# A change to a kernel

A Trainium2 kernel in Tile for eight cores. Each change is traced through the code before it is run; then its result is given, and at the end why.

## The inputs

From the reference program:

~~~python
kernel_name = 'mk_prb_d2_jaxref_r8_4d9aff'
~~~

The reference program's inputs, by name, type and shape, before any split over the cores:

~~~text
L0_attn_x: bfloat16 [4, 1024, 256]
L0_attn_w_dq: bfloat16 [256, 96]
L0_attn_g_q: bfloat16 [96]
L0_attn_w_uq: bfloat16 [96, 3072]
L0_attn_w_dkv: bfloat16 [256, 64]
L0_attn_w_kr: bfloat16 [256, 64]
L0_attn_g_kv: bfloat16 [64]
L0_attn_w_uk: bfloat16 [64, 2048]
L0_attn_w_uv: bfloat16 [64, 2048]
L0_attn_w_o: bfloat16 [2048, 256]
L0_ffn_W0: bfloat16 [1024, 256]
L0_ffn_bias0: bfloat16 [1024]
L0_ffn_W1: bfloat16 [256, 1024]
L0_ffn_bias1: bfloat16 [256]
L1_attn_W_q: bfloat16 [256, 256]
L1_attn_W_kv: bfloat16 [256, 256]
L1_attn_W_o: bfloat16 [256, 256]
L1_ffn_gate_w: bfloat16 [256, 768]
L1_ffn_up_w: bfloat16 [256, 768]
L1_ffn_down_w: bfloat16 [768, 256]
L1_ffn_gate_scale: bfloat16 [768]
L1_ffn_up_scale: bfloat16 [768]
L1_ffn_down_scale: bfloat16 [256]
~~~

## The kernel

This version passes the check below.

~~~python
import numpy as np
import ml_dtypes
import concourse.bass as bass
from concourse.libnrt import PhysicalAddress, get_dma_mask_from_physical, logical_to_physical_core_id
from concourse import mybir
F = mybir.ActivationFunctionType
A = mybir.AluOpType
AX = mybir.AxisListType
BF = mybir.dt.bfloat16
F32 = mybir.dt.float32
NPBF = ml_dtypes.bfloat16
SCALE = 192.0 ** -0.5
ET = mybir.EngineType
PACK = [[0], [1], [7, 2], [3, 6], [5, 4]]
PITCH = 704
def _offsets():
    off = {}
    for g, js in enumerate(PACK):
        o = 0
        for j in js:
            off[j] = (g, o)
            o += 512 - 64 * j
    return off
OFF = _offsets()
def input_shard_spec():
    e = ("core_a", "core_b", "hbm")
    return {
        "L0_attn_x": (("core_a", "core_b"), None, None),
        "L0_attn_w_uq": (None, e),
        "L0_attn_w_uk": (None, e),
        "L0_attn_w_uv": (None, e),
        "L0_attn_w_o": (e, None),
        "L0_ffn_W0": (e, None),
        "L0_ffn_W1": (None, e),
        "L1_ffn_gate_w": (None, e),
        "L1_ffn_up_w": (None, e),
        "L1_ffn_down_w": (None, e),
        "L1_ffn_down_scale": (e,),
        "L1_ffn_gate_scale": (e,),
    }
def _consts():
    c = {}
    c["ident"] = np.eye(128, dtype=np.float32).astype(NPBF)
    m = np.zeros((2, 128, 64), np.float32)
    for r in range(2):
        m[r] = np.arange(128)[:, None] <= 64 * r + np.arange(64)[None, :]
    d = 64
    inv = 1.0 / 10000.0 ** (np.arange(0, d, 2, dtype=np.float32) / d)
    fr = np.outer(np.arange(1024, dtype=np.float32), inv)
    cos, sin = np.cos(fr), np.sin(fr)
    rk = np.concatenate([cos, cos, -sin, sin], axis=1)
    c["ropek"] = rk.reshape(8, 128, 128).transpose(1, 0, 2).reshape(128, 1024).astype(NPBF)
    C = np.concatenate([cos, cos], axis=1).T
    S = np.concatenate([-sin, sin], axis=1).T
    tq = np.zeros((2, 128, 2, 512), np.float32)
    for r in range(2):
        pos = (np.arange(8)[:, None] * 128 + r * 64 + np.arange(64)[None, :]).reshape(-1)
        tq[r, 0:64, 0] = C[:, pos]
        tq[r, 64:128, 0] = C[:, pos]
        tq[r, 0:64, 1] = S[:, pos]
        tq[r, 64:128, 1] = S[:, pos]
    c["byr"] = np.concatenate([tq.reshape(2, 128, 1024), m], axis=2).astype(NPBF)
    n = np.arange(16)
    R = np.zeros((16, 8))
    I = np.zeros((16, 8))
    R[:, 0] = 0.25
    I[:, 0] = 0.25 * (-1.0) ** n
    for k in range(1, 8):
        R[:, k] = np.sqrt(2) / 4 * np.cos(2 * np.pi * k * n / 16)
        I[:, k] = np.sqrt(2) / 4 * np.sin(2 * np.pi * k * n / 16)
    dft = np.zeros((128, 2, 8, 8))
    for h in range(8):
        dft[16 * h:16 * h + 16, 0, h] = R
        dft[16 * h:16 * h + 16, 1, h] = I
    HR = np.zeros((16, 8))
    HI = np.zeros((16, 8))
    HX = np.zeros((16, 8))
    HR[:, 0] = 1 / 16
    HI[:, 0] = (-1.0) ** n / 16
    for k in range(1, 8):
        t = 2 * np.pi * k * n / 16
        HR[:, k] = np.cos(t) / 16
        HI[:, k] = -np.cos(t) / 16
        HX[:, k] = np.sin(t) / 16
    idft = np.zeros((128, 3, 8, 8))
    for h in range(8):
        for i, H in enumerate((HR, HI, HX)):
            idft[16 * h:16 * h + 16, i, h] = H
    ind = np.zeros((128, 4, 8), np.float32)
    for t in range(4):
        ind[:64, t, 2 * t] = 1
        ind[64:, t, 2 * t + 1] = 1
    tri = np.arange(128)[None, :] >= np.arange(128)[:, None]
    c["misc"] = np.concatenate([dft.reshape(128, 128), idft.reshape(128, 192), ind.reshape(128, 32), tri, np.kron(np.eye(16), np.ones((8, 8)))], axis=1).astype(NPBF)
    sel = np.zeros((8, 8, 8, 8, 64), np.float32)
    for p in range(8):
        r = p & 1
        for j in range(8):
            for jp in range(8):
                if jp < 2 * (j // 2):
                    sel[p, p, jp, j] = 1
                if jp < j or (jp == j and r == 1):
                    sel[p, p ^ 1, jp, j] = 1
    sel = sel.reshape(8, 8, 2, 4, 512).transpose(0, 1, 3, 2, 4).reshape(8, 32, 1024)
    c["sel"] = sel.astype(NPBF)
    return c
def routes(logical, node):
    first = logical - logical % 8
    phys = [logical_to_physical_core_id(first + r, node, trn_type="TRN2") for r in range(8)]
    masks = [get_dma_mask_from_physical(p, phys[0]) for p in phys]
    return masks + [PhysicalAddress.from_phys(phys[0], node_id=node)], sum(bin(m).count("1") for m in masks)
def halves(mask):
    bits = [1 << e for e in range(16) if mask >> e & 1]
    n = len(bits) // 2
    return sum(bits[:n]), sum(bits[n:])
def kernel(tc, ins, outs):
    nc = tc.nc
    V, S_, T, G, SP = nc.vector, nc.scalar, nc.tensor, nc.gpsimd, nc.sync
    out = outs[0]
    cst = {k: nc.inline_tensor(v, name="c_" + k) for k, v in _consts().items()}
    i = lambda n: ins[n]
    pid = SP.partition_id()
    r = SP.snap(pid % 2, min_val=0, max_val=1)
    pidv = SP.snap(pid, min_val=0, max_val=7)
    rv = V.snap(V.partition_id() % 2, min_val=0, max_val=1)
    with tc.sbuf_pool(name="w", bufs=1) as w, tc.sbuf_pool(name="d", bufs=2) as dp, tc.psum_pool(name="ps", bufs=1) as ps:
        def wt(name, shape, dt=BF):
            return w.tile(shape, dt, name=name)
        def tmp(name, shape, dt=BF, bufs=2):
            return dp.tile(shape, dt, name=name, tag=name, bufs=bufs)
        def psS():
            return ps.tile([128, 2, 512], F32, name="psS", tag="S", bufs=2)
        def psO(shape):
            return ps.tile(shape, F32, name="psO", tag="O", bufs=2)
        def psM(shape=[128, 512]):
            return ps.tile(shape, F32, name="psM", tag="m", bufs=2)
        def psMb():
            return ps.tile([128, 1024], BF, name="psMb", tag="m", bufs=2)
        AW = wt("AW", [96, 8, 384])
        CW = wt("CW", [128, 8, 960])
        GU = wt("GU", [128, 4, 768])
        BS = [wt(f"BS{h}", [32, 256]) for h in range(2)]
        ALL = [wt(f"ALL{t}", [128, 4, 2, 256]) for t in range(4)]
        msched = tc.manual_schedule(engines={ET.PE, ET.Activation, ET.DVE, ET.Pool, ET.SP})
        msched.__enter__()
        XK = wt("XK", [128, 8, 256])
        xv = i("L0_attn_x")[0].rearrange("(j p) d -> p j d", p=128)
        wuq = wt("wuq", [96, 2, 192])
        wuk = wt("wuk", [64, 256])
        ident = wt("ident", [128, 128])
        wl = wt("wl", [128, 2, 224])
        rk = wt("rk", [128, 8, 128])
        SP.dma_start(out=XK[:, 0:4], in_=xv[:, 0:4])
        SP.dma_start(out=wuq[:].rearrange("l h c -> l (h c)"), in_=i("L0_attn_w_uq")[:, :])
        SP.dma_start(out=XK[:, 4:8], in_=xv[:, 4:8])
        S_.preload_act_table_set("natural_log_exp_and_others")
        S_.dma_start(out=ident[:], in_=cst["ident"][:, :])
        SP.dma_start(out=wuk[:], in_=i("L0_attn_w_uk")[:, :])
        for a, b, n in ((64, 128, "dkv"), (0, 64, "kr"), (128, 224, "dq")):
            SP.dma_start(out=wl[:, :, a:b], in_=i("L0_attn_w_" + n).rearrange("(k p) n -> p k n", p=128))
        SP.dma_start(out=rk[:].rearrange("p j d -> p (j d)"), in_=cst["ropek"][:, :])
        rows = wt("rows", [16, 128])
        V.memset(rows[:], 0.0)
        gkv = i("L0_attn_g_kv").rearrange("(o n) -> o n", o=1)
        G.dma_start(out=rows[0:1, 0:96], in_=i("L0_attn_g_q").rearrange("(o n) -> o n", o=1))
        G.dma_start(out=rows[1:2, 0:64], in_=gkv)
        G.dma_start(out=rows[1:2, 64:128], in_=gkv)
        G.dma_start(out=rows[2:10, :], in_=i("L0_ffn_bias0").rearrange("(n p) -> n p", p=128))
        G.dma_start(out=rows[10:16, :], in_=i("L1_ffn_up_scale").rearrange("(n p) -> n p", p=128))
        byr = wt("byr", [128, 1088])
        SP.dma_start(out=byr[:], in_=cst["byr"][bass.ds(r, 1)].rearrange("o p f -> (o p) f"))
        rq = byr[:, 0:1024].rearrange("p (a f) -> p a f", a=2)
        mask = byr[:, 1024:1088]
        w0 = wt("w0", [128, 256])
        SP.dma_start(out=w0[:], in_=i("L0_ffn_W0")[:, :])
        w1 = wt("w1", [128, 2, 128])
        SP.dma_start(out=w1[:], in_=i("L0_ffn_W1").rearrange("(k p) n -> p k n", p=128))
        wuv = wt("wuv", [64, 256])
        SP.dma_start(out=wuv[:], in_=i("L0_attn_w_uv")[:, :])
        wo = wt("wo", [128, 2, 256])
        SP.dma_start(out=wo[:], in_=i("L0_attn_w_o").rearrange("(h c) n -> c h n", c=128))
        gud = wt("gud", [128, 576])
        for q, n in enumerate(("gate", "up")):
            SP.dma_start(out=gud[:, 192 * q:192 * q + 192].rearrange("p (k n) -> p k n", k=2), in_=i(f"L1_ffn_{n}_w").rearrange("(k p) n -> p k n", p=128))
        SP.dma_start(out=gud[:, 384:576].rearrange("p (k n) -> p k n", k=6), in_=i("L1_ffn_down_w").rearrange("(k p) n -> p k n", p=128))
        dsc = wt("dsc", [128, 32])
        SP.dma_start(out=dsc[:], in_=i("L1_ffn_down_scale").rearrange("(o n) -> o n", o=1).broadcast_to([128, 32]))
        gsc = wt("gsc", [128, 96])
        SP.dma_start(out=gsc[:], in_=i("L1_ffn_gate_scale").rearrange("(o n) -> o n", o=1).broadcast_to([128, 96]))
        misc = wt("misc", [128, 608])
        SP.dma_start(out=misc[:], in_=cst["misc"][:, :])
        Wqk = wt("Wqk", [128, 3, 2, 256])
        for a, n in enumerate(("q", "kv", "o")):
            SP.dma_start(out=Wqk[:, a], in_=i("L1_attn_W_" + n).rearrange("(k p) n -> p k n", p=128))
        XO = wt("XO", [128, 4, 256])
        xov = i("L0_attn_x")[0].rearrange("(t s two c) d -> two s c t d", s=2, two=2, c=64)
        for s in range(2):
            SP.dma_start(out=XO[64 * s:64 * s + 64], in_=xov[bass.ds(r, 1), s].rearrange("o c t d -> (o c) t d"))
        b1 = wt("b1", [128, 256])
        SP.dma_start(out=b1[:], in_=i("L0_ffn_bias1").rearrange("(o n) -> o n", o=1).broadcast_to([128, 256]))
        sel = wt("sel", [32, 2, 512])
        SP.dma_start(out=sel[:].rearrange("p a f -> p (a f)"), in_=cst["sel"][bass.ds(pidv, 1)].rearrange("o p f -> (o p) f"))
        coll = tc.collective(replica_groups=[list(range(8))], shared_outs=[AW[:], CW[:], GU[:], BS[0][:], BS[1][:]] + [a[:] for a in ALL], sems=9)
        cc = coll.__enter__()
        def share(k, dst, src, pat):
            inc = cc.remote_dma_broadcast_einops(dst, src, remote_sem=cc.sems[k], repeat=pat)
            cc.wait_inc(cc.sems[k], inc, acquire=[dst])
        P = [wt(f"P{b}", [128, 5, 2, PITCH]) for b in range(2)]
        KV = wt("KV", [128, 8, 130])
        epsl = wt("epsl", [128, 2], F32)
        V.memset(epsl[:, 0:1], 1e-5)
        V.memset(epsl[:, 1:2], 1e-6)
        ones = wt("ones", [96, 96])
        V.memset(ones[:], 1.0)
        V.memset(KV[:, :, 128:129], 1.0)
        for b in range(2):
            V.memset(P[b][:, :, :, 0:64], 0.0)
        def rsqrt(dst, src, scale, eps, shape):
            t = tmp(f"ln{shape[1]}", shape, F32)
            if eps is None:
                S_.activation(t[:], src, F.Ln, scale=scale)
            else:
                S_.activation(t[:], src, F.Ln, scale=scale, bias=epsl[:, eps:eps + 1])
            S_.activation(dst, t[:], F.Exp, scale=-0.5)
        st = wt("st", [128, 8, 6], F32)
        mv = wt("mv", [128, 8, 2], F32)
        rs = wt("rs", [128, 8], F32)
        vec = wt("vec", [128, 16], F32)
        gk1 = wt("gk1", [128, 1], F32)
        xn = wt("xn", [128, 8, 256])
        xnT = wt("xnT", [128, 2, 1024])
        xoT = wt("xoT", [128, 2, 512])
        rkk = wt("rkk", [128, 8], F32)
        ssk = wt("ssk", [128, 8], F32)
        KT = wt("KT", [128, 1024])
        mineA = wt("mineA", [96, 384])
        uT = wt("uT", [128, 320])
        qlT = wt("qlT", [96, 512])
        lats = {}
        def stats(js):
            for j in js:
                V.bn_stats(st[:, j], XK[:, j])
        def aggr(js):
            for j in js:
                V.bn_aggr(mv[:, j], st[:, j])
        def normalise(E, js):
            for j in js:
                E.tensor_scalar(xn[:, j], XK[:, j], mv[:, j, 0:1], rs[:, j:j + 1], A.subtract, A.mult)
        def transp(h):
            if h == 0:
                pts = [psMb(), psMb()]
                ptv = [pts[k][:, 0:512] for k in range(2)]
            else:
                big = ps.tile([128, 2, 1024], BF, name="psSb", tag="S", bufs=2)
                ptv = [big[:, k, 0:512] for k in range(2)]
            for k in range(2):
                for j in range(4 * h, 4 * h + 4):
                    T.transpose(ptv[k][:, (j - 4 * h) * 128:(j - 4 * h) * 128 + 128], xn[:, j, k * 128:(k + 1) * 128], ident[:])
            for k in range(2):
                (S_.copy if k == 0 and h == 1 else V.tensor_copy)(xnT[:, k, 512 * h:512 * h + 512], ptv[k])
        def own(h):
            V.tensor_copy(xoT[:, :, 256 * h:256 * h + 256].rearrange("p k (j o c) -> p k j o c", j=4, o=1),
                          xnT[:, :, 512 * h:512 * h + 512].rearrange("p k (j two c) -> p k j two c", j=4, two=2)[:, :, :, bass.ds(rv, 1)])
        def latents(h):
            if h == 0:
                lats["t"] = psS()
            lats[h] = lats["t"][:, h]
            lv = lats[h].rearrange("p (j c) -> p j c", j=4)
            for jj in range(4):
                j = 4 * h + jj
                for k in range(2):
                    T.matmul(lv[:, jj], xnT[:, k, j * 128:(j + 1) * 128], wl[:, k, 0:128], start=(k == 0), stop=(k == 1))
        kt_ = {}
        def keysA(h):
            lv = lats[h].rearrange("p (j c) -> p j c", j=4)
            hs = slice(4 * h, 4 * h + 4)
            sq = tmp("sqk", [128, 4, 64])
            S_.activation(sq[:], lv[:, :, 64:128], F.Square)
            kt_[h] = (tmp("t1", [128, 4, 64]), tmp("t2", [128, 4, 64]))
            V.tensor_tensor(kt_[h][0][:], lv[:, :, 0:64], rk[:, hs, 0:64], A.mult)
            V.tensor_reduce(ssk[:, hs], sq[:], AX.X, A.add)
        def keysB(h):
            lv = lats[h].rearrange("p (j c) -> p j c", j=4)
            hs = slice(4 * h, 4 * h + 4)
            t1, t2 = kt_[h]
            rsqrt(rkk[:, hs], ssk[:, hs], 1.0 / 64, 1, [128, 4])
            V.tensor_tensor(t2[:, :, 0:32], lv[:, :, 32:64], rk[:, hs, 64:96], A.mult)
            V.tensor_tensor(t2[:, :, 32:64], lv[:, :, 0:32], rk[:, hs, 96:128], A.mult)
            V.tensor_tensor(KV[:, hs, 64:128], lv[:, :, 64:128], rkk[:, hs].unsqueeze(2).broadcast_to([128, 4, 64]), A.mult)
            V.tensor_tensor(KV[:, hs, 0:64], t1[:], t2[:], A.add)
        def keysT(h):
            pt = psMb()
            for jj in range(4):
                T.transpose(pt[:, jj * 128:(jj + 1) * 128], KV[:, 4 * h + jj, 0:128], ident[:])
            S_.activation(KT[:, 512 * h:512 * h + 512], pt[:, 0:512], F.Copy, scale=gk1[:])
        qls, qsqs = {}, {}
        def q_lat(h):
            qls[h] = psO([128, 512])
            for k in range(2):
                T.matmul(qls[h][0:96, 0:256], wl[:, k, 128:224], xoT[:, k, 256 * h:256 * h + 256], start=(k == 0), stop=(k == 1))
            qsqs[h] = tmp("qsq", [96, 256])
            S_.activation(qsqs[h][:], qls[h][0:96, 0:256], F.Square)
        rqqs = {}
        def q_rms(h):
            qs = psM() if h == 0 else psO([128, 512])
            T.matmul(qs[0:96, 0:256], ones[:], qsqs[h][:], start=True, stop=True)
            rqqs[h] = tmp("rqq", [96, 256], F32)
            S_.activation(rqqs[h][:], qs[0:96, 0:256], F.Ln, scale=1.0 / 96, bias=epsl[0:96, 1:2])
            S_.activation(rqqs[h][:], rqqs[h][:], F.Exp, scale=-0.5)
        def q_norm(h):
            V.scalar_tensor_tensor(qlT[:, 256 * h:256 * h + 256], qls[h][0:96, 0:256], vec[0:96, 0:1], rqqs[h][:], A.mult, A.mult)
        Q = wt("Q", [128, 8, 2, 512])
        oT = wt("oT", [128, 8, 512])
        rec = wt("rec", [128, 16, 4], F32)
        tt_ = {}
        def q_pe(p, c=slice(0, 512), E=None):
            t12 = tmp("t12", [128, 2, 512])
            prs = []
            for a in range(2):
                pr = psM()
                T.matmul(pr[:, 0:c.stop - c.start], AW[:, p, 128 * a:128 * a + 128], qlT[:, c], start=True, stop=True)
                prs.append(pr)
            for a in range(2):
                V.tensor_tensor(t12[:, a, c], prs[a][:, 0:c.stop - c.start], rq[:, a, c], A.mult)
            for hh in range(2):
                (E or G).tensor_tensor(Q[0:64, p, hh, c], t12[64 * hh:64 * hh + 64, 0, c], t12[64 * hh:64 * hh + 64, 1, c], A.add)
        def q_ab(p):
            ab = psM()
            T.matmul(ab[:], AW[:, p, 256:384], qlT[:], start=True, stop=True)
            S_.copy(Q[64:128, p, 0], ab[0:64])
            V.tensor_copy(Q[64:128, p, 1], ab[64:128])
        def q_ab_half(h):
            c = slice(256 * h, 256 * h + 256)
            ab = psM()
            T.matmul(ab[:, 0:256], AW[:, 0, 256:384], qlT[:, c], start=True, stop=True)
            for hh in range(2):
                S_.copy(Q[64:128, 0, hh, c], ab[64 * hh:64 * hh + 64, 0:256])
        def scores(p, g):
            Pb = P[p % 2]
            js = PACK[g]
            sp = psS()
            n = 0
            for j in js:
                N = 512 - 64 * j
                for hh in range(2):
                    T.matmul(sp[:, hh, n:n + N], KT[:, j * 128:(j + 1) * 128], Q[:, p, hh, 64 * j:512], start=True, stop=True)
                n += N
            S_.activation(Pb[:, g, :, 64:64 + n], sp[:, :, 0:n], F.Exp, scale=SCALE)
        def causal(p, g):
            Pb = P[p % 2]
            js = PACK[g]
            if len(js) == 1:
                v = Pb[:, g, :, 64:128]
                V.tensor_tensor(v, v, mask.unsqueeze(1).broadcast_to([128, 2, 64]), A.mult)
            else:
                d = 512 - 64 * js[0]
                v = Pb[:, g, :, 64:64 + 2 * d].rearrange("p h (b c) -> p h b c", b=2)[:, :, :, 0:64]
                V.tensor_tensor(v, v, mask.unsqueeze(1).unsqueeze(1).broadcast_to([128, 2, 2, 64]), A.mult)
        def pv(p, hh):
            Pb = P[p % 2]
            O = psO([128, 4, 65])
            for t in range(4):
                for j in range(2 * t + 2):
                    g, o = OFF[j]
                    c0 = 64 + o + 128 * t - 64 * j
                    T.matmul(O[:, t], Pb[:, g, hh, c0:c0 + 128], KV[:, j, 64:129], start=(j == 0), stop=(j == 2 * t + 1))
            if hh == 0:
                tt_[p] = tmp("ON", [128, 4, 128])
            rc = rec[:, 2 * p + hh]
            V.reciprocal(rc, O[:, :, 64])
            V.tensor_tensor(tt_[p][:, :, 64 * hh:64 * hh + 64], O[:, :, 0:64], rc.unsqueeze(2).broadcast_to([128, 4, 64]), A.mult)
        def o_T(p):
            pt = psMb()
            for t in range(4):
                T.transpose(pt[:, t * 128:(t + 1) * 128], tt_[p][:, t], ident[:])
            V.tensor_copy(oT[:, p], pt[:, 0:512])
        one = wt("one", [128, 1], F32)
        V.memset(one[:], 1.0)
        early = wt("early", [1, 1])
        V.tensor_copy(early[:], ones[0:1, bass.ds(rv, 1)])
        zero = wt("zero", [128, 512])
        V.memset(zero[:], 0.0)
        def warm(n, w_=512):
            z = ps.tile([128, 512], F32, name="psW", tag="O", bufs=2)
            for _ in range(n):
                T.matmul(z[:, 0:w_], zero[:, 0:128], zero[:, 0:w_], start=True, stop=True)
        def row_ok():
            ok = wt("ok", [128, 64], F32)
            rf = rec[:].rearrange("p a t -> p (a t)")
            V.tensor_scalar(ok[:], rf, 1e-30, None, A.is_ge)
            V.scalar_tensor_tensor(ok[:], rf, 1e30, ok[:], A.is_le, A.mult)
            cnt = wt("cnt", [128, 1], F32)
            V.tensor_reduce(cnt[:], ok[:], AX.X, A.add)
            return cnt
        def row_count(cnt):
            pc = psM()
            T.matmul(pc[0:1, 0:1], one[:], cnt[:], start=True, stop=True)
            good = wt("good", [1, 1], mybir.dt.int32)
            V.tensor_copy(good[:], pc[0:1, 0:1])
            return good
        def slow_attention():
            MB = P[1][:].rearrange("p g h c -> p (g h c)")[:, 1024:1536].bitcast(F32)
            V.memset(MB[0:64], 0.0)
            V.memset(MB[64:128], 1.0)
            pm = psM()
            T.matmul(pm[0:64, 0:128], mask, ident[:], start=True, stop=True)
            T.matmul(pm[64:128, 0:128], mask, ident[:], start=True, stop=True)
            V.tensor_copy(MB[0:64, 0:128], pm[0:64, 0:128])
            V.tensor_copy(MB[64:128, 128:256], pm[64:128, 0:128])
            V.tensor_scalar(MB, MB, 1.0, 1e30, A.subtract, A.mult)
            sp = psS()
            flat = [b[:].rearrange("p g h c -> p (g h c)") for b in P]
            with tc.For_i(0, 8) as p:
                on = tmp("ON", [128, 4, 128])
                for hh in range(2):
                    for t in range(4):
                        N = 256 * t + 256
                        spf = sp[:].rearrange("p a f -> p (a f)")
                        for a in range((N + 511) // 512):
                            w_ = min(512, N - 512 * a)
                            T.matmul(sp[:, a, 0:w_], Q[:, bass.ds(p, 1), hh, 128 * t:128 * t + 128].rearrange("p o c -> p (o c)"), KT[:, 512 * a:512 * a + w_], start=True, stop=True)
                        sS = flat[0][:, 0:2048].bitcast(F32)
                        if t:
                            V.tensor_copy(sS[:, 0:N - 256], spf[:, 0:N - 256])
                        V.tensor_tensor(sS[:, N - 256:N], spf[:, N - 256:N], MB, A.add)
                        mx = tmp("mx", [128, 1], F32)
                        V.tensor_reduce(mx[:], sS[:, 0:N], AX.X, A.max)
                        V.tensor_scalar(mx[:], mx[:], -SCALE, None, A.mult)
                        Pq = flat[0][:, 2048:3072]
                        S_.activation(Pq[:, 0:N], sS[:, 0:N], F.Exp, scale=SCALE, bias=mx[:])
                        pt = psMb()
                        for j in range(2 * t + 2):
                            T.transpose(pt[:, 128 * j:128 * j + 128], Pq[:, 128 * j:128 * j + 128], ident[:])
                        PT = flat[1][:, 0:1024]
                        S_.copy(PT[:, 0:N], pt[:, 0:N])
                        O = psO([128, 512])
                        for j in range(2 * t + 2):
                            T.matmul(O[:, 0:65], PT[:, 128 * j:128 * j + 128], KV[:, j, 64:129], start=(j == 0), stop=(j == 2 * t + 1))
                        rc = tmp("rc", [128, 1], F32)
                        V.reciprocal(rc[:], O[:, 64:65])
                        V.tensor_scalar(on[:, t, 64 * hh:64 * hh + 64], O[:, 0:64], rc[:], None, A.mult)
                pt = psMb()
                for t in range(4):
                    T.transpose(pt[:, t * 128:(t + 1) * 128], on[:, t], ident[:])
                V.tensor_copy(oT[:, bass.ds(p, 1)].rearrange("p o f -> p (o f)"), pt[:, 0:512])
        warm(8)
        stats(range(4))
        aggr(range(4))
        rsqrt(rs[:, 0:4], mv[:, 0:4, 1], 1.0, 0, [128, 4])
        stats(range(4, 6))
        s67 = wt("s67", [128, 2, 2], F32)
        junk = wt("junk", [128, 256])
        def act_stats(e):
            S_.activation(junk[:], XK[:, 6 + e], F.Copy, accum_out=s67[:, 0, e:e + 1])
            S_.activation(junk[:], XK[:, 6 + e], F.Square, accum_out=s67[:, 1, e:e + 1])
        act_stats(0)
        pa = psMb()
        for h in range(2):
            T.transpose(pa[:, h * 96:h * 96 + 96], wuq[:, h, 0:128], ident[0:96, 0:96])
        warm(1)
        for h in range(2):
            T.transpose(pa[:, 192 + h * 64:256 + h * 64], wuk[:, h * 128:h * 128 + 128], ident[0:64, 0:64])
        S_.copy(uT[:], pa[:, 0:320])
        act_stats(1)
        G.tensor_copy(mineA[:, 0:128].rearrange("l (g c) -> l g c", g=2), wuq[:, :, 128:192])
        G.tensor_copy(mineA[:, 128:256].rearrange("l (g s c) -> l g s c", g=2, s=2)[:, :, 0], wuq[:, :, 160:192])
        G.tensor_copy(mineA[:, 128:256].rearrange("l (g s c) -> l g s c", g=2, s=2)[:, :, 1], wuq[:, :, 128:160])
        warm(2)
        pw = psM()
        for h in range(2):
            T.matmul(pw[0:96, h * 64:h * 64 + 64], uT[:, h * 96:h * 96 + 96], uT[:, 192 + h * 64:256 + h * 64], start=True, stop=True)
        S_.copy(mineA[:, 256:384], pw[0:96, 0:128])
        normalise(V, range(4))
        aggr(range(4, 6))
        share(0, AW[:], mineA[:], "R p f -> S p R f")
        for t in range(4):
            G.memset(ALL[t][:], 0.0)
        transp(0)
        own(0)
        m2 = wt("m2", [128, 2], F32)
        V.tensor_scalar(mv[:, 6:8, 0], s67[:, 0], 1.0 / 256, None, A.mult)
        V.tensor_tensor(m2[:], mv[:, 6:8, 0], mv[:, 6:8, 0], A.mult)
        V.scalar_tensor_tensor(mv[:, 6:8, 1], s67[:, 1], 1.0 / 256, m2[:], A.mult, A.subtract)
        rsqrt(rs[:, 4:8], mv[:, 4:8, 1], 1.0, 0, [128, 4])
        warm(1)
        latents(0)
        q_lat(0)
        normalise(V, range(4, 8))
        pv_ = psM()
        T.matmul(pv_[:, 0:16], rows[:], ident[0:16, 0:16], start=True, stop=True)
        V.tensor_copy(vec[:], pv_[:, 0:16])
        V.memset(gk1[0:64], 1.0)
        V.tensor_copy(gk1[64:128], vec[64:128, 1:2])
        gkf = vec[:, 1:2]
        warm(1)
        q_rms(0)
        q_norm(0)
        transp(1)
        own(1)
        warm(3)
        q_lat(1)
        q_pe(0, slice(0, 256), G)
        keysA(0)
        q_rms(1)
        q_ab_half(0)
        latents(1)
        q_norm(1)
        keysB(0)
        q_pe(0, slice(256, 512), V)
        q_ab_half(1)
        keysT(0)
        keysA(1)
        keysB(1)
        mineC = wt("mineC", [128, 960])
        mineG = wt("mineG", [128, 384])
        wuvT = wt("wuvT", [128, 128])
        GW = wt("GW", [128, 2, 2, 2, 128])
        HW = wt("HW", [128, 3, 256])
        WoT = wt("WoT", [128, 2, 256])
        dft, idft = misc[:, 0:128], misc[:, 128:320].rearrange("p (a f) -> p a f", a=3)
        ind, tri = misc[:, 320:352].rearrange("p (t f) -> p t f", t=4), misc[:, 352:480]
        hblk = misc[:, 480:608]
        def prep_a():
            pt = psMb()
            for k in range(2):
                T.transpose(pt[:, k * 128:(k + 1) * 128], w0[:, k * 128:(k + 1) * 128], ident[:])
                T.transpose(pt[:, 256 + k * 128:384 + k * 128], w1[:, k], ident[:])
                T.transpose(pt[:, 512 + k * 64:576 + k * 64], wuv[:, k * 128:k * 128 + 128], ident[0:64, 0:64])
            V.tensor_copy(wuvT[:], pt[:, 512:640])
            V.tensor_copy(mineC[:, 0:512], pt[:, 0:512])
        def prep_b():
            po = psO([128, 512])
            for g in range(2):
                T.matmul(po[64 * g:64 * g + 64, 0:256], wuvT[:, 64 * g:64 * g + 64], wo[:, g], start=True, stop=True)
            V.tensor_scalar(mineC[:, 512:768], po[:, 0:256], gkf, None, A.mult)
        def prep_fp8():
            mt = wt("mt", [128, 576])
            V.tensor_scalar(mt[:].bitcast(mybir.dt.uint16), gud[:].bitcast(mybir.dt.uint16), 0x7F80, None, A.bitwise_and)
            V.tensor_scalar(mt[:], mt[:], 2.0 ** -6, 1.5 * 2.0 ** 20, A.max, A.mult)
            f = wt("ft", [128, 576], F32)
            G.tensor_tensor(f[:], gud[:], mt[:], A.add)
            G.tensor_tensor(f[:, 0:192], f[:, 0:192], mt[:, 0:192], A.subtract)
            G.tensor_tensor(mineG[:, 0:192].rearrange("p (k n) -> p k n", k=2), f[:, 0:192].rearrange("p (k n) -> p k n", k=2), gsc[:].unsqueeze(1).broadcast_to([128, 2, 96]), A.mult)
            G.tensor_tensor(mineG[:, 192:384], f[:, 192:384], mt[:, 192:384], A.subtract)
            G.tensor_tensor(f[:, 384:576], f[:, 384:576], mt[:, 384:576], A.subtract)
            fd = f[:, 384:576].rearrange("p (k n) -> p k n", k=6)
            G.tensor_tensor(fd, fd, vec[:, 10:16].unsqueeze(2).broadcast_to([128, 6, 32]), A.mult)
            G.tensor_tensor(mineC[:, 768:960].rearrange("p (k n) -> p k n", k=6), fd, dsc[:].unsqueeze(1).broadcast_to([128, 6, 32]), A.mult)
        def prep_gw(ty):
            pg = psO([128, 512])
            for m in range(2):
                for k in range(2):
                    T.matmul(pg[:, (m * 2 + k) * 128:(m * 2 + k) * 128 + 128], Wqk[:, ty, k, m * 128:(m + 1) * 128], dft, start=True, stop=True)
            for m in range(2):
                V.tensor_copy(GW[:, m, ty].rearrange("p ri (k f) -> p k ri f", k=2), pg[:, m * 256:(m + 1) * 256].rearrange("p (k ri f) -> p k ri f", k=2, ri=2))
        def prep_wo():
            pt = ps.tile([128, 1024], BF, name="psOb", tag="O", bufs=2)
            for k in range(2):
                for m in range(2):
                    T.transpose(pt[:, k * 256 + m * 128:k * 256 + m * 128 + 128], Wqk[:, 2, m, k * 128:(k + 1) * 128], ident[:])
            V.tensor_copy(WoT[:].rearrange("p k n -> p (k n)"), pt[:, 0:512])
        def prep_hw(ty):
            ph = psO([128, 512])
            for k in range(2):
                T.matmul(ph[64 * k:64 * k + 64, 0:256], idft[:, ty], WoT[:, k], start=True, stop=True)
            V.tensor_copy(HW[:, ty], ph[:, 0:256])
        for p in range(8):
            scores(p, 0)
            if p > 0:
                causal(p - 1, 4)
            if p < 7:
                q_pe(p + 1)
            causal(p, 0)
            scores(p, 1)
            if p == 0:
                keysT(1)
            if p > 0:
                pv(p - 1, 0)
            causal(p, 1)
            scores(p, 2)
            if p < 7:
                q_ab(p + 1)
            if p > 1:
                o_T(p - 2)
            if p == 0:
                prep_fp8()
                prep_a()
            causal(p, 2)
            scores(p, 3)
            if p > 0:
                pv(p - 1, 1)
            else:
                prep_b()
                share(1, CW[:], mineC[:], "R p f -> S p R f")
            causal(p, 3)
            scores(p, 4)
            if p == 1:
                prep_gw(0)
            elif p == 2:
                prep_gw(1)
            elif p == 3:
                prep_wo()
            elif p > 3 and p < 7:
                prep_hw(p - 4)
            if p == 1:
                share(2, GU[:].rearrange("p k (R c) -> p k R c", R=8), mineG[:].rearrange("p (k c) -> p k c", k=4), "R p k c -> S p k R c")
            if p == 2:
                G.tensor_tensor(XO[:], XO[:], b1[:].unsqueeze(1).broadcast_to([128, 4, 256]), A.add)
        causal(7, 4)
        DT = wt("DT", [128, 8, 512])
        def ffn0(nn):
            pd = psS()
            for e in range(2):
                for k in range(2):
                    T.matmul(pd[:, e], CW[:, 2 * nn + e, k * 128:(k + 1) * 128], xoT[:, k], start=(k == 0), stop=(k == 1))
            for e in range(2):
                n = 2 * nn + e
                S_.activation(DT[:, n], pd[:, e], F.Gelu, bias=vec[:, 2 + n:3 + n])
        o_T(6)
        ffn0(0)
        pv(7, 0)
        ffn0(1)
        pv(7, 1)
        ffn0(2)
        o_T(7)
        cnt = row_ok()
        ffn0(3)
        S_.preload_act_table_set("natural_log_exp_and_others")
        x1 = wt("x1", [128, 4, 256], F32)
        st2 = wt("st2", [128, 4, 6], F32)
        mv2 = wt("mv2", [128, 4, 2], F32)
        rs2 = wt("rs2", [128, 4], F32)
        xn2 = wt("xn2", [128, 4, 256])
        xn2T = wt("xn2T", [128, 2, 512])
        KH = wt("KH", [128, 4, 256])
        qT = wt("qT", [128, 2, 2, 256])
        fT = wt("fT", [128, 6, 512])
        cumS = wt("cumS", [128, 2, 2, 256])
        pr = wt("pr", [128, 2, 4, 256])
        OUT = wt("OUT", [128, 4, 256])
        acc, acc2, ktm, qtm = {}, {}, {}, {}
        def e_down(h, n0, n1):
            if n0 == 0:
                acc[h] = psS()
            for n in range(n0, n1):
                for u in range(2):
                    t = 2 * h + u
                    T.matmul(acc[h][:, u, 0:256], DT[:, n, t * 128:(t + 1) * 128], CW[:, n, 256:512], start=(n == 0), stop=False)
        def proj(t):
            for p in range(8):
                T.matmul(acc[t // 2][:, t % 2, 0:256], oT[:, p, t * 128:(t + 1) * 128], CW[:, p, 512:768], start=False, stop=(p == 7))
        def resid(h):
            ts = slice(2 * h, 2 * h + 2)
            V.tensor_tensor(x1[:, ts], acc[h][:, :, 0:256], XO[:, ts], A.add)
            for t in (2 * h, 2 * h + 1):
                V.bn_stats(st2[:, t], x1[:, t])
            for t in (2 * h, 2 * h + 1):
                V.bn_aggr(mv2[:, t], st2[:, t])
            rsqrt(rs2[:, ts], mv2[:, ts, 1], 1.0, 0, [128, 2])
        def ln2(h):
            for t in (2 * h, 2 * h + 1):
                V.tensor_scalar(xn2[:, t], x1[:, t], mv2[:, t, 0:1], rs2[:, t:t + 1], A.subtract, A.mult)
        def ln2T(h):
            pt = psMb()
            ptv = pt[:, 0:512].rearrange("p (k u c) -> p k u c", k=2, u=2)
            for u in range(2):
                for k in range(2):
                    T.transpose(ptv[:, k, u], xn2[:, 2 * h + u, k * 128:(k + 1) * 128], ident[:])
            S_.copy(xn2T[:, :, 256 * h:256 * h + 256], pt[:, 0:512].rearrange("p (k c) -> p k c", k=2))
        def kv_mm(h):
            ktm[h] = psM([128, 2, 256])
            for u in range(2):
                for k in range(2):
                    t = 2 * h + u
                    T.matmul(ktm[h][:, u], xn2T[:, k, t * 128:(t + 1) * 128], GW[:, k, 1].rearrange("p b c -> p (b c)"), start=(k == 0), stop=(k == 1))
            sq = tmp("sq2", [128, 512])
            S_.activation(sq[:], ktm[h][:], F.Square)
            return sq
        def kv_red(h, sq):
            n2 = tmp("n2", [128, 32], F32)
            V.tensor_reduce(n2[:].rearrange("p (a h) -> p a h", a=2), sq[:].rearrange("p (a ri h f) -> p a h ri f", a=2, ri=2, h=16), AX.XY, A.add)
            return n2
        def kv_norm(h, n2):
            rn = tmp("rn", [128, 32], F32)
            rsqrt(rn[:], n2[:], 1.0, None, [128, 32])
            for u in range(2):
                V.tensor_tensor(KH[:, 2 * h + u].rearrange("p (ri h f) -> p ri h f", ri=2, h=16), ktm[h][:, u].rearrange("p (ri h f) -> p ri h f", ri=2, h=16),
                                rn[:, u * 16:(u + 1) * 16].unsqueeze(1).unsqueeze(3).broadcast_to([128, 2, 16, 8]), A.mult)
        def q_mm(h):
            qtm[h] = psO([128, 2, 256])
            for ri in range(2):
                for k in range(2):
                    T.matmul(qtm[h][:, ri], GW[:, k, 0, ri], xn2T[:, k, 256 * h:256 * h + 256], start=(k == 0), stop=(k == 1))
            sq = tmp("sq3", [128, 2, 256])
            S_.activation(sq[:], qtm[h][:], F.Square)
            return sq
        def q_fin(h, sq):
            pn = psM()
            for ri in range(2):
                T.matmul(pn[:, 0:256], hblk, sq[:, ri], start=(ri == 0), stop=(ri == 1))
            rh = tmp("rh", [128, 256], F32)
            S_.activation(rh[:], pn[:, 0:256], F.Ln)
            S_.activation(rh[:], rh[:], F.Exp, scale=-0.5)
            V.tensor_tensor(qT[:, h], qtm[h][:], rh[:].unsqueeze(1).broadcast_to([128, 2, 256]), A.mult)
        def sums(h):
            pb = psM()
            for t in (2 * h, 2 * h + 1):
                T.matmul(pb[0:4, 0:256], ind[:, t, 4 * h:4 * h + 4], KH[:, t], start=(t == 2 * h), stop=(t == 2 * h + 1))
            bs = wt(f"bs{h}", [4, 256])
            V.tensor_copy(bs[:], pb[0:4, 0:256])
            share(3 + h, BS[h][:], bs[:], "R p f -> S (R p) f")
        def ffn1_mm(h, nn):
            pg = psS()
            for e in range(2):
                n = 2 * nn + e
                for q in range(2):
                    for k in range(2):
                        T.matmul(pg[:, e, 256 * q:256 * q + 256], GU[:, 2 * q + k, n * 128:(n + 1) * 128], xn2T[:, k, 256 * h:256 * h + 256], start=(k == 0), stop=(k == 1))
            return pg
        def ffn1_act(h, nn, pg):
            sg = tmp("sg", [128, 2, 256])
            S_.activation(sg[:], pg[:, :, 0:256], F.Silu)
            V.tensor_tensor(fT[:, 2 * nn:2 * nn + 2, 256 * h:256 * h + 256], pg[:, :, 256:512], sg[:], A.mult)
        def running(h):
            cum = psM([128, 2, 256])
            for ri in range(2):
                for b in range(h + 1):
                    T.matmul(cum[:, ri], BS[b][:, ri * 128:(ri + 1) * 128], sel[:, b, 256 * h:256 * h + 256], start=(b == 0), stop=False, skip_group_check=True)
                for t in range(2):
                    T.matmul(cum[:, ri, t * 128:(t + 1) * 128], KH[:, 2 * h + t, ri * 128:(ri + 1) * 128], tri, start=False, stop=True, skip_group_check=True)
            S_.copy(cumS[:, h], cum[:])
            V.tensor_tensor(pr[:, h, 0:2], cumS[:, h], qT[:, h], A.mult)
            V.tensor_tensor(pr[:, h, 2], cumS[:, h, 1], qT[:, h, 0], A.mult)
            V.tensor_tensor(pr[:, h, 3], cumS[:, h, 0], qT[:, h, 1], A.mult)
        def down(t):
            a = psO([128, 512])[:, 0:256]
            acc2[t] = a
            for n in range(6):
                T.matmul(a.rearrange("p (R c) -> p R c", R=8), fT[:, n, t * 128:(t + 1) * 128], CW[:, :, 768 + 32 * n:800 + 32 * n], start=(n == 0), stop=False)
        ov = out.rearrange("b (t s p) d -> t s p b d", t=4, s=2)
        def finish(t):
            h, u = t // 2, t % 2
            for c in range(4):
                T.matmul(acc2[t], pr[:, h, c, u * 128:u * 128 + 128], HW[:, min(c, 2)], start=False, stop=(c == 3))
            V.tensor_tensor(OUT[:, t], acc2[t], x1[:, t], A.add)
            for arm in tc.SwitchCoreId([ET.Pool], n=128):
                sends, total = routes(arm.logical, arm.node_id_4)
                moves = []
                for s_, mask in enumerate(halves(sends[arm.logical % 8])):
                    moves.append(bass.RemoteDMATransfer(
                        dma_engine_mask=mask,
                        srcs=[OUT[64 * s_:64 * s_ + 64, t]],
                        dsts=[bass.Dst(ALL[t][64 * (arm.logical & 1):64 * (arm.logical & 1) + 64, arm.logical % 8 // 2, s_], rid=sends[8].rid, pnc=sends[8].pnc, write_sem=cc.sems[5 + t].sem)],
                        alu_op=bass.HOSTGEN_ALU_COPY))
                cc.remote_dma_fused(moves)
                if arm.logical % 8 == 0:
                    cc.wait_inc(cc.sems[5 + t], total, acquire=[ALL[t][:]])
        def store(t):
            for s_ in range(2):
                (SP if s_ == 0 or t < 2 else S_).dma_start(out=ov[t, s_], in_=ALL[t][:, :, s_])
        e_down(0, 0, 4)
        good = row_count(cnt)
        e_down(0, 4, 8)
        gv = nc.values_load(good[0:1, 0:1], min_val=0, max_val=8192, skip_runtime_bounds_check_because="a count of 128 x 64 flags")
        with tc.If(gv < 8192):
            slow_attention()
        proj(0)
        proj(1)
        resid(0)
        e_down(1, 0, 8)
        ln2(0)
        proj(2)
        ln2T(0)
        proj(3)
        ks0 = kv_mm(0)
        qs0 = q_mm(0)
        resid(1)
        n20 = kv_red(0, ks0)
        ln2(1)
        kv_norm(0, n20)
        g0 = ffn1_mm(0, 0)
        q_fin(0, qs0)
        S_.preload_act_table_set("silu_and_others")
        sums(0)
        ln2T(1)
        g1 = ffn1_mm(0, 1)
        ffn1_act(0, 0, g0)
        ks1 = kv_mm(1)
        ffn1_act(0, 1, g1)
        qs1 = q_mm(1)
        n21 = kv_red(1, ks1)
        g2 = ffn1_mm(0, 2)
        ffn1_act(0, 2, g2)
        S_.preload_act_table_set("natural_log_exp_and_others")
        running(0)
        g3 = ffn1_mm(1, 0)
        kv_norm(1, n21)
        q_fin(1, qs1)
        S_.preload_act_table_set("silu_and_others")
        sums(1)
        down(0)
        finish(0)
        down(1)
        finish(1)
        g4 = ffn1_mm(1, 1)
        ffn1_act(1, 0, g3)
        g5 = ffn1_mm(1, 2)
        store(0)
        ffn1_act(1, 1, g4)
        ffn1_act(1, 2, g5)
        store(1)
        running(1)
        down(2)
        finish(2)
        down(3)
        finish(3)
        store(2)
        store(3)
        msched.__exit__(None, None, None)
        coll.__exit__(None, None, None)
~~~

## The check

Each version is built for the chip and then run in the instruction-level simulator with its race detector on. The run must end, and the outputs must be finite and agree with the reference within bounds. A version can fail by a data race, a semaphore race, a deadlock, NaN or inf, wrong values, a read of memory that it has not written, or a refusal by the build. The simulator fills memory that was never written with NaN and refuses most reads of bytes that still belong to an earlier tile. Tile gives a tile its slot at its first write; tiles of one tag take their slots in the order in which the code first writes them, while other ready work may be reordered; a deadlock over slots is found when the kernel is built.

## Change 1, to the kernel above

~~~diff
--- before.py
+++ after.py
@@ -200,7 +200,7 @@
         SP.dma_start(out=b1[:], in_=i("L0_ffn_bias1").rearrange("(o n) -> o n", o=1).broadcast_to([128, 256]))
         sel = wt("sel", [32, 2, 512])
         SP.dma_start(out=sel[:].rearrange("p a f -> p (a f)"), in_=cst["sel"][bass.ds(pidv, 1)].rearrange("o p f -> (o p) f"))
-        coll = tc.collective(replica_groups=[list(range(8))], shared_outs=[AW[:], CW[:], GU[:], BS[0][:], BS[1][:]] + [a[:] for a in ALL], sems=9)
+        coll = tc.collective(replica_groups=[list(range(8))], shared_outs=[AW[:], CW[:], GU[:], BS[0][:], BS[1][:]] + [a[:] for a in ALL], sems=13)
         cc = coll.__enter__()
         def share(k, dst, src, pat):
             inc = cc.remote_dma_broadcast_einops(dst, src, remote_sem=cc.sems[k], repeat=pat)
@@ -247,17 +247,12 @@
             for j in js:
                 E.tensor_scalar(xn[:, j], XK[:, j], mv[:, j, 0:1], rs[:, j:j + 1], A.subtract, A.mult)
         def transp(h):
-            if h == 0:
-                pts = [psMb(), psMb()]
-                ptv = [pts[k][:, 0:512] for k in range(2)]
-            else:
-                big = ps.tile([128, 2, 1024], BF, name="psSb", tag="S", bufs=2)
-                ptv = [big[:, k, 0:512] for k in range(2)]
+            big = ps.tile([128, 2, 1024], BF, name="psSb", tag="S", bufs=2)
+            for j in range(4):
+                for k in range(2):
+                    T.transpose(big[:, k, j * 128:(j + 1) * 128], xn[:, 4 * h + j, k * 128:(k + 1) * 128], ident[:])
             for k in range(2):
-                for j in range(4 * h, 4 * h + 4):
-                    T.transpose(ptv[k][:, (j - 4 * h) * 128:(j - 4 * h) * 128 + 128], xn[:, j, k * 128:(k + 1) * 128], ident[:])
-            for k in range(2):
-                (S_.copy if k == 0 and h == 1 else V.tensor_copy)(xnT[:, k, 512 * h:512 * h + 512], ptv[k])
+                (S_.copy if k == 1 and h == 1 else V.tensor_copy)(xnT[:, k, 512 * h:512 * h + 512], big[:, k, 0:512])
         def own(h):
             V.tensor_copy(xoT[:, :, 256 * h:256 * h + 256].rearrange("p k (j o c) -> p k j o c", j=4, o=1),
                           xnT[:, :, 512 * h:512 * h + 512].rearrange("p k (j two c) -> p k j two c", j=4, two=2)[:, :, :, bass.ds(rv, 1)])
@@ -443,72 +438,68 @@
                 for t in range(4):
                     T.transpose(pt[:, t * 128:(t + 1) * 128], on[:, t], ident[:])
                 V.tensor_copy(oT[:, bass.ds(p, 1)].rearrange("p o f -> p (o f)"), pt[:, 0:512])
-        warm(8)
+        warm(7)
         stats(range(4))
         aggr(range(4))
         rsqrt(rs[:, 0:4], mv[:, 0:4, 1], 1.0, 0, [128, 4])
         stats(range(4, 6))
         s67 = wt("s67", [128, 2, 2], F32)
         junk = wt("junk", [128, 256])
-        def act_stats(e):
-            S_.activation(junk[:], XK[:, 6 + e], F.Copy, accum_out=s67[:, 0, e:e + 1])
-            S_.activation(junk[:], XK[:, 6 + e], F.Square, accum_out=s67[:, 1, e:e + 1])
-        act_stats(0)
+        def act_stats(e, sq):
+            S_.activation(junk[:], XK[:, 6 + e], F.Square if sq else F.Copy, accum_out=s67[:, int(sq), e:e + 1])
+        act_stats(0, False)
+        act_stats(0, True)
         pa = psMb()
         for h in range(2):
             T.transpose(pa[:, h * 96:h * 96 + 96], wuq[:, h, 0:128], ident[0:96, 0:96])
-        warm(1)
         for h in range(2):
             T.transpose(pa[:, 192 + h * 64:256 + h * 64], wuk[:, h * 128:h * 128 + 128], ident[0:64, 0:64])
         S_.copy(uT[:], pa[:, 0:320])
-        act_stats(1)
+        act_stats(1, False)
         G.tensor_copy(mineA[:, 0:128].rearrange("l (g c) -> l g c", g=2), wuq[:, :, 128:192])
         G.tensor_copy(mineA[:, 128:256].rearrange("l (g s c) -> l g s c", g=2, s=2)[:, :, 0], wuq[:, :, 160:192])
         G.tensor_copy(mineA[:, 128:256].rearrange("l (g s c) -> l g s c", g=2, s=2)[:, :, 1], wuq[:, :, 128:160])
-        warm(2)
+        normalise(V, range(4))
+        aggr(range(4, 6))
+        transp(0)
+        own(0)
         pw = psM()
         for h in range(2):
             T.matmul(pw[0:96, h * 64:h * 64 + 64], uT[:, h * 96:h * 96 + 96], uT[:, 192 + h * 64:256 + h * 64], start=True, stop=True)
         S_.copy(mineA[:, 256:384], pw[0:96, 0:128])
-        normalise(V, range(4))
-        aggr(range(4, 6))
+        act_stats(1, True)
         share(0, AW[:], mineA[:], "R p f -> S p R f")
-        for t in range(4):
-            G.memset(ALL[t][:], 0.0)
-        transp(0)
-        own(0)
         m2 = wt("m2", [128, 2], F32)
         V.tensor_scalar(mv[:, 6:8, 0], s67[:, 0], 1.0 / 256, None, A.mult)
         V.tensor_tensor(m2[:], mv[:, 6:8, 0], mv[:, 6:8, 0], A.mult)
         V.scalar_tensor_tensor(mv[:, 6:8, 1], s67[:, 1], 1.0 / 256, m2[:], A.mult, A.subtract)
+        warm(1)
+        q_lat(0)
         rsqrt(rs[:, 4:8], mv[:, 4:8, 1], 1.0, 0, [128, 4])
-        warm(1)
         latents(0)
-        q_lat(0)
-        normalise(V, range(4, 8))
         pv_ = psM()
         T.matmul(pv_[:, 0:16], rows[:], ident[0:16, 0:16], start=True, stop=True)
         V.tensor_copy(vec[:], pv_[:, 0:16])
+        normalise(V, range(4, 8))
+        q_rms(0)
+        warm(2)
+        transp(1)
+        own(1)
+        q_norm(0)
         V.memset(gk1[0:64], 1.0)
         V.tensor_copy(gk1[64:128], vec[64:128, 1:2])
         gkf = vec[:, 1:2]
-        warm(1)
-        q_rms(0)
-        q_norm(0)
-        transp(1)
-        own(1)
-        warm(3)
         q_lat(1)
-        q_pe(0, slice(0, 256), G)
         keysA(0)
         q_rms(1)
+        latents(1)
+        q_pe(0, slice(0, 256), G)
         q_ab_half(0)
-        latents(1)
+        keysB(0)
         q_norm(1)
-        keysB(0)
+        keysT(0)
         q_pe(0, slice(256, 512), V)
         q_ab_half(1)
-        keysT(0)
         keysA(1)
         keysB(1)
         mineC = wt("mineC", [128, 960])
@@ -604,6 +595,8 @@
                 prep_hw(p - 4)
             if p == 1:
                 share(2, GU[:].rearrange("p k (R c) -> p k R c", R=8), mineG[:].rearrange("p (k c) -> p k c", k=4), "R p k c -> S p k R c")
+            if 2 <= p < 6:
+                G.memset(ALL[p - 2][:], 0.0)
             if p == 2:
                 G.tensor_tensor(XO[:], XO[:], b1[:].unsqueeze(1).broadcast_to([128, 4, 256]), A.add)
         causal(7, 4)
@@ -752,7 +745,8 @@
                         srcs=[OUT[64 * s_:64 * s_ + 64, t]],
                         dsts=[bass.Dst(ALL[t][64 * (arm.logical & 1):64 * (arm.logical & 1) + 64, arm.logical % 8 // 2, s_], rid=sends[8].rid, pnc=sends[8].pnc, write_sem=cc.sems[5 + t].sem)],
                         alu_op=bass.HOSTGEN_ALU_COPY))
-                cc.remote_dma_fused(moves)
+                cc.remote_dma_fused(moves, local_sem=cc.sems[9 + t])
+                cc.wait_inc(cc.sems[9 + t], bin(sends[arm.logical % 8]).count("1"), acquire_for_writing=[OUT[:, t]])
                 if arm.logical % 8 == 0:
                     cc.wait_inc(cc.sems[5 + t], total, acquire=[ALL[t][:]])
         def store(t):
~~~

### Trace

1. The hunks in order.
 - `sems=9` becomes `sems=13`.
 - `transp` always takes a `[128, 2, 1024]` BF tile of tag "S"; the loop nest becomes j outer, k inner; the ScalarE copy for h=1 moves from k=0 to k=1.
 - Prologue: `warm(8)` becomes `warm(7)` and other warms are dropped or moved. `act_stats` is split by `sq`. `normalise`, `transp(0)`, `own(0)` move ahead of `pw`. The `ALL` memsets leave. `q_lat(0)`, `q_rms(0)`, `q_norm(0)`, `latents(1)`, `keysB(0)`, `keysT(0)` are reordered.
 - Main loop: `G.memset(ALL[p - 2][:], 0.0)` for p = 2..5.
 - `finish`: `local_sem=cc.sems[9 + t]` and a `wait_inc` on it with `acquire_for_writing=[OUT[:, t]]`.

2. Semaphore indices. `share` uses 0, 1, 2, 3 and 4; `5 + t` gives 5..8; `9 + t` gives 9..12. Thirteen are requested, so index 12 exists and none is shared between two streams.

3. PSUM space. A "S" tile is 2 x 1024 x 2 B = 4096 B, the same two banks as `psS` (2 x 512 x 4 B). S holds 4 banks, O 2, m 2: eight of eight, unchanged. `big[:, k]` is one whole bank, so k=0 and k=1 are in different banks. Alternating transposes between them clears only `has_written` bits, and nothing accumulates there. Columns 0:512 of each bank are written by four transposes of 128 and exactly `big[:, k, 0:512]` is read.

4. With h=1, VectorE reads bank k=0 while ScalarE reads bank k=1. Could that collide? The Trainium skill's PSUM page raises a collision only for one bank and quadrant; these are different banks.

5. Tag "S" order of first writes: `transp(0)` slot 0, `latents(0)` slot 1, `transp(1)` slot 0, then `scores(0, 0)` and `scores(0, 1)`. `transp(1)` needs the two VectorE copies of `transp(0)`, traced earlier. `latents(1)` writes half 1 of the existing `lats["t"]` and takes no slot. `scores(0, 0)` may need `lats["t"]`'s slot; its last readers are in `keysB(1)`, traced before the loop. No wait points forward. While `latents(1)` writes the second bank, `keysB(0)` may read the first: different banks.

6. Tag "m": `pa`, `pw`, `pv_`, `q_rms(0)`'s `qs`, two `pr`, `ab`, `keysT(0)`'s `pt`, two `pr`, `ab`. `pv_` follows `S_.copy(uT[:], ...)`; `qs` follows the ScalarE copy of `pw`; the first `pr` follows `V.tensor_copy(vec[:], ...)`; the second follows the Ln of `q_rms(0)`. `ab` and `pt` follow the two `V.tensor_tensor` reads in `q_pe`, and the later ones follow `S_.copy` in `q_ab_half(0)` and the activation in `keysT(0)`. Every release precedes its claimant in code order.

7. Tag "O": `warm(7)`, `warm(1)`, `qls[0]`, `warm(2)`, `qls[1]`, `q_rms(1)`. `qls[1]` takes the slot of `warm(2)`, which nothing reads. `q_rms(1)` takes the slot of `qls[0]`, whose last reader is `q_norm(0)`; that call stands before `q_lat(1)`. In the loop `prep_b` at p=0 follows `q_norm(1)`. No deadlock here.

8. Is anything read before its writer? `normalise(V, range(4))` needs `mv` 0..3 and `rs[:, 0:4]`, both earlier. The four `act_stats` calls fill `s67[:, 0, 0]`, `[1, 0]`, `[0, 1]`, `[1, 1]` before `m2`. `rsqrt(rs[:, 4:8], ...)` follows `aggr(range(4, 6))` and the `mv[:, 6:8, 1]` write, and precedes `normalise(V, range(4, 8))`. `q_lat(0)` reads `xoT` 0:256 after `own(0)`; `q_lat(1)` reads 256:512 after `own(1)`. `q_norm(0)` reads `vec` and `rqqs[0]`, both earlier. `keysT(0)` reads `gk1` and `KV` columns 0:128 of tiles 0..3, written by the two gk1 lines and `keysB(0)`. `q_norm(1)` completes `qlT` before `q_pe(0, slice(256, 512), V)`. All are present.

9. Moved memsets: could core 0's late memset of `ALL[3]` overlap a peer's remote write? Pool order alone would not settle it, since issue is not completion. At p=5 the memset of `ALL[3]` ends the iteration; at p=6 `q_pe(7)` issues `G.tensor_tensor` on `Q[0:64, 7]`, later on Pool. `scores(7, g)` on TensorE reads those bytes, so it waits for that later Pool tick. TensorE then goes on to `sums(0)`, VectorE copies `bs`, and `share(3, ...)` broadcasts it. Each peer's `running(0)` reads `BS[0]` after a wait counting the broadcast from all cores, core 0 among them; `OUT` and its send in `finish(0)` follow from that. Hence all four memsets precede every remote write into `ALL`. For ALL[0..2] the same chain holds with more room.

10. On cores other than 0 `store(t)` reads `ALL[t]` with no remote wait. Indices `p - 2` = 0, 1, 2, 3 cover all four tiles, so every byte is zeroed; SP's read depends on the memset. The `ALL` tiles have one slot each in pool "w", so the later memset contends with no one.

11. The local wait in `finish`. The transfers are split by `halves(mask)`: the two halves partition the mask's set bits, so engine counts add up to `bin(sends[...]).count("1")`. The receiver counts `total` as the sum of set bits over the eight masks, one increment per engine, and that passes. The local threshold is the same per-engine count for one sender. Each `9 + t` is used by one `finish` only, and no other core's send adds to it. The exact local increment is set in a helper not printed; the printed arithmetic agrees with the remote side.

12. Could that wait hang the Pool queue? It follows its own send, whose source `OUT[:, t]` is already written. On core 0 the receive wait comes after its own send and local wait. Peers' sends need nothing later from a stalled core: each send for t=0 needs only shares 3 and earlier. For t=2, `running(1)` needs share 4, from `sums(1)`, which is traced before `finish(0)`. No cycle. `OUT[:, t]` is written once, so acquiring it for writing leaves no write racing the read.

13. Weighing. No slot cycle, missing writer or bank clash was found. The riskiest new access is `G.memset(ALL[p - 2][:], 0.0)` against peers' writes on core 0, closed by Pool's `q_pe(7)` add feeding `scores(7, g)` before `share(3 + h, BS[h][:], ...)`. The residual doubt is the unprinted local increment. The forecast is that the version passes.

Verdict before the run: it passes the check (chance of passing: 84 in 100).

### Result

The version passed the check.

## Why change 1 passed

A near version failed with a data race:

~~~text
concourse.bass_interp.WorkerRaceCondition: Worker process crashed during simulation: 1 (exit code 1)
Worker 1 raised bass_rust.RaceCondition: Multi-core race on ALL3_115: prior op issued by core 0, current op issued by core 7 (detected on core 0)
WRITE(ALL3_115) without proper synchronization with prior op WRITE(ALL3_115) which is core 0 Pool instruction #41, but this WRITE is only synchronized with core 0 Pool instructions through #40.
Prior Instruction I-1094 :  PL Memset out=[dt.bfloat16@ALL3_115_set:[[2048, 128], [1, 2048]]] mode=Const constant=0  update:S[Pool_88]++1 layer=timed_kernel
[cut]
~~~

From that version to this one:

~~~diff
--- before.py
+++ after.py
@@ -596,6 +596,6 @@
             if p == 1:
                 share(2, GU[:].rearrange("p k (R c) -> p k R c", R=8), mineG[:].rearrange("p (k c) -> p k c", k=4), "R p k c -> S p k R c")
-            if 3 <= p < 7:
-                G.memset(ALL[p - 3][:], 0.0)
+            if 2 <= p < 6:
+                G.memset(ALL[p - 2][:], 0.0)
             if p == 2:
                 G.tensor_tensor(XO[:], XO[:], b1[:].unsqueeze(1).broadcast_to([128, 4, 256]), A.add)
~~~

The easiest place to break is the late zeroing of `ALL` on core 0, which every peer later overwrites with its own `OUT` rows. `G.memset(ALL[p - 2][:], 0.0)` under `if 2 <= p < 6:` puts the memset of `ALL[3]` at p=5. At p=6 `q_pe(7)` adds into `Q[0:64, 7]` on Pool, and `scores(7, g)` reads those bytes, so TensorE waits for a Pool count that includes the memset. The near version's message shows that such a memset adds one to Pool's semaphore: `update:S[Pool_88]++1`. `sums(0)` follows on TensorE; its `bs` goes out in `share(3 + h, BS[h][:], ...)`, which each peer's `running(0)` needs before any `finish`.

The near version, `if 3 <= p < 7:`, zeroes `ALL[3]` at p=6, after `q_pe(7)`, the last Pool result that `scores` consumes. The message agrees: the memset is Pool `#41` and core 7's write is ordered only "through #40", likely the second add of `q_pe(7)`. The deciding rule comes from the code and the message: a peer's write is ordered only after Pool work whose completion reached it through a chain of waits or drains, here through data it consumed.

On a chip. No chip run of this version is shown, and a pass in the simulator leaves that open.

The trace in hindsight. The forecast was right, and step 9 decided it: p=5 memset, p=6 add, `scores(7, g)`, share 3. The near version confirms that chain.

Step 12 is false in treating "the receive wait" as a Pool wait that could leave a "stalled core". `cc.wait_inc` by default executes nothing and holds no engine; later writes of `OUT[:, t]`, or later accesses of `ALL[t]`, wait, and the kernel's end waits for every announced count.

Step 10's "with no remote wait" is false: `store(t)` stands after the join and waits for the largest count over the arms, which the join pads on the other cores.

Step 11 rested on an unprinted helper for the local increment; the pass settles that doubt in the simulator.

To carry over. When the memset of a buffer that peers write is moved later, check that a later result of the same engine, after the memset, still feeds the data that peers wait for before they write.
